# A change to a kernel

A Trainium2 kernel in Tile for eight cores. Each change is traced through the code before it is run; then its result is given, and at the end why.

## The inputs

From the reference program:

~~~python
kernel_name = 'mk_seq_postln_d1_jaxref_r4_d46044'
~~~

The reference program's inputs, by name, type and shape, before any split over the cores:

~~~text
L0_attn_x: bfloat16 [32, 512, 256]
L0_attn_Wq: bfloat16 [256, 256]
L0_attn_Wk: bfloat16 [256, 256]
L0_attn_Wv: bfloat16 [256, 256]
L0_attn_Wf1: bfloat16 [256, 32]
L0_attn_Wf2: bfloat16 [32, 256]
L0_attn_Wbeta: bfloat16 [256, 8]
L0_attn_Wog1: bfloat16 [256, 32]
L0_attn_Wog2: bfloat16 [32, 256]
L0_attn_norm_w: bfloat16 [256]
L0_attn_Wo: bfloat16 [256, 256]
L0_ffn_W: bfloat16 [256, 256]
L0_ffn_b: bfloat16 [256]
L0_ffn_lora_down: bfloat16 [4, 100]
L0_ffn_lora_up: bfloat16 [50, 4]
L0_ffn_down_aux: bfloat16 [100, 256]
L0_ffn_up_aux: bfloat16 [256, 50]
~~~

## The kernel

This version passes the check below.

~~~python
import numpy as np
import ml_dtypes
import concourse.bass as bass
from concourse import mybir
BF = mybir.dt.bfloat16
F32 = mybir.dt.float32
OP = mybir.AluOpType
AF = mybir.ActivationFunctionType
AX = mybir.AxisListType
NSEG = 8
E_CLAMP = 8886110.5
def input_shard_spec():
    return {"L0_attn_x": (("core_a", "core_b", "hbm"), None, None)}
def _consts():
    bf = ml_dtypes.bfloat16
    ident = np.eye(128, dtype=np.float32).astype(bf)
    ones_bd = np.kron(np.eye(4, dtype=np.float32), np.ones((32, 32), np.float32)).astype(bf)
    mc = np.zeros((2, 64, 2, 8, 2, 2, 4), np.float32)
    for b in range(2):
        for cp in range(4):
            for cc in range(2):
                base = cp * 16 + cc * 8
                for ty in range(2):
                    for t in range(8):
                        e = t if ty == 1 else t - 1
                        for r in range(8):
                            if e >= 4 and 4 <= r <= e:
                                mc[b, base + r, cc, t, ty, b, cp] = -1.0
                            if e <= 3 and e < r <= 3:
                                mc[b, base + r, cc, t, ty, b, cp] = 1.0
    mc = mc.reshape(128, 256)
    am = np.zeros((4, 2, 8, 2, 2, 8), np.uint32)
    for cc in range(2):
        for t in range(8):
            am[:, cc, : t + 1, :, cc, t] = 1
    am = am.reshape(128, 16)
    cm = np.zeros((4, 2, 16, 2), np.float32)
    cm[:, 0, :, 0] = 1.0
    cm[:, 1, :, 1] = 1.0
    return ident, ones_bd, mc, am, cm.reshape(128, 2)
def _body(tc, ins, outs, exchange=True, dbg=None):
    nc = tc.nc
    x = ins["L0_attn_x"]
    out = outs[0]
    NS = mybir.DependencyInfo(mybir.DependencyClass.NoSync, mybir.DependencyReason.DATA)
    in_order = [False]
    class Bank:
        def __init__(self, t):
            self.t = t
            self.first = None
        def mm(self, o, lhsT, rhs):
            i = nc.tensor.matmul(o, lhsT, rhs, start=self.first is None, stop=True, skip_group_check=True)
            if self.first is None:
                self.first = i
            elif not in_order[0]:
                tc.add_manual_dep(i.ins, self.first.ins.name, NS, reason="bank start")
            return i
    ident_np, ones_np, mc_np, am_np, cm_np = _consts()
    cm_d = nc.inline_tensor(cm_np, name="c_cm")
    ident_d = nc.inline_tensor(ident_np, name="c_ident")
    ones_d = nc.inline_tensor(ones_np, name="c_ones")
    mc_d = nc.inline_tensor(mc_np, name="c_mc")
    am_d = nc.inline_tensor(am_np, name="c_am")
    from contextlib import ExitStack
    with ExitStack() as es:
        cp_ = es.enter_context(tc.tile_pool(name="const", bufs=1))
        wk = es.enter_context(tc.tile_pool(name="work", bufs=1))
        xp = es.enter_context(tc.tile_pool(name="xin", bufs=5))
        wk2 = es.enter_context(tc.tile_pool(name="work2", bufs=2))
        sm = es.enter_context(tc.tile_pool(name="small", bufs=2))
        gp = es.enter_context(tc.tile_pool(name="pgen", bufs=4, space=bass.MemoryType.PSUM))
        sp = es.enter_context(tc.tile_pool(name="pseq", bufs=1, space=bass.MemoryType.PSUM))
        ident = cp_.tile([128, 128], BF, name="ident")
        ones_bd = cp_.tile([128, 128], BF, name="ones_bd")
        mc = cp_.tile([128, 256], F32, name="mc")
        am = cp_.tile([128, 16], mybir.dt.uint32, name="am")
        cmask = cp_.tile([128, 2], F32, name="cmask")
        xsegs = {}
        def load_x(s):
            xt = xp.tile([128, 2, 256], BF, name="xt")
            xsegs[s] = xt
            for b in range(4):
                nc.sync.dma_start(
                    out=xt[(b % 2) * 64 : (b % 2) * 64 + 64, b // 2, :], in_=x[b, s * 64 : s * 64 + 64, :]
                )
        nc.sync.dma_start(out=ident[:], in_=ident_d[:, :])
        load_x(0)
        wq = cp_.tile([128, 2, 256], BF, name="wq")
        wk_ = cp_.tile([128, 2, 256], BF, name="wk_")
        wv = cp_.tile([128, 2, 256], BF, name="wv")
        wo = cp_.tile([128, 2, 256], BF, name="wo")
        wfg = cp_.tile([128, 2, 64], BF, name="wfg")
        w2 = cp_.tile([64, 256], BF, name="w2")
        wb = cp_.tile([128, 2, 8], BF, name="wb")
        wbe = cp_.tile([128, 2, 8, 32], BF, name="wbe")
        nw = cp_.tile([128, 2], BF, name="nw")
        nc.sync.dma_start(out=wfg[:, :, 0:32], in_=ins["L0_attn_Wf1"][:, :].rearrange("(k p) n -> p k n", p=128))
        nc.sync.dma_start(out=wfg[:, :, 32:64], in_=ins["L0_attn_Wog1"][:, :].rearrange("(k p) n -> p k n", p=128))
        nc.sync.dma_start(out=w2[0:32, :], in_=ins["L0_attn_Wf2"][:, :])
        nc.sync.dma_start(out=w2[32:64, :], in_=ins["L0_attn_Wog2"][:, :])
        nc.sync.dma_start(out=mc[:], in_=mc_d[:, :])
        nc.sync.dma_start(out=wk_[:], in_=ins["L0_attn_Wk"][:, :].rearrange("(k p) n -> p k n", p=128))
        nc.sync.dma_start(out=ones_bd[:], in_=ones_d[:, :])
        nc.sync.dma_start(out=wb[:], in_=ins["L0_attn_Wbeta"][:, :].rearrange("(k p) n -> p k n", p=128))
        nc.sync.dma_start(out=wq[:], in_=ins["L0_attn_Wq"][:, :].rearrange("(k p) n -> p k n", p=128))
        nc.sync.dma_start(out=wv[:], in_=ins["L0_attn_Wv"][:, :].rearrange("(k p) n -> p k n", p=128))
        nc.sync.dma_start(out=am[:], in_=am_d[:, :])
        nc.sync.dma_start(out=cmask[:], in_=cm_d[:, :])
        nc.sync.dma_start(out=wo[:], in_=ins["L0_attn_Wo"][:, :].rearrange("(k p) n -> p k n", p=128))
        with nc.allow_non_contiguous_dma(reason="norm weights on partitions"):
            nc.sync.dma_start(out=nw[:], in_=ins["L0_attn_norm_w"][:].rearrange("(k p) -> p k", p=128))
        load_x(1)
        nc.vector.tensor_copy(wbe[:], wb[:].unsqueeze(3).broadcast_to((128, 2, 8, 32)))
        wbe_f = wbe[:].rearrange("p k h c -> p k (h c)")
        eps6 = cp_.tile([128, 1], F32, name="eps6")
        eps6k = cp_.tile([128, 1], F32, name="eps6k")
        one1 = cp_.tile([128, 1], F32, name="one1")
        nc.vector.memset(eps6[:], 1e-6)
        nc.vector.memset(eps6k[:], 4e-6)
        nc.vector.memset(one1[:], 1.0)
        def zeros(name, shape, n, eng=None):
            ts = []
            for i in range(n):
                t = cp_.tile(shape, BF, name=f"{name}{i}")
                (eng or nc.gpsimd).memset(t[:], 0.0)
                ts.append(t)
            return ts
        vx = zeros("vx", [128, 16, 2, 32], 1, nc.vector)
        tm = zeros("tm", [128, 32, 32], 1, nc.vector)
        ttm = zeros("ttm", [128, 32, 32], 1, nc.vector)
        cbd = zeros("cbd", [128, 4, 32, 32], 1, nc.vector)
        at = zeros("at", [128, 32, 16], 3)
        rsbd = zeros("rsbd", [128, 4, 32, 32], 1)
        tbd = zeros("tbd", [128, 4, 32, 32], 1, nc.vector)
        xrbd = zeros("xrbd", [128, 4, 32, 32], 1)
        ksbd = zeros("ksbd", [128, 4, 32, 32], 1, nc.vector)
        sbd = zeros("sbd", [128, 4, 32, 32], 1)
        wbd = zeros("wbd", [128, 4, 32, 32], 1)
        tbd += zeros("tbdb", [128, 4, 32, 32], 1)
        xrbd += zeros("xrbdb", [128, 4, 32, 32], 1)
        ksbd += zeros("ksbdb", [128, 4, 32, 32], 1)
        for t_ in (tm[0], ttm[0]):
            for i in range(32):
                nc.vector.memset(t_[:, i, i : i + 1], 1.0)
        wet = cp_.tile([128, 2, 256], BF, name="wet")
        wfin = cp_.tile([128, 2, 256], BF, name="wfin")
        ua = cp_.tile([128, 2, 50], BF, name="ua")
        da = cp_.tile([100, 256], BF, name="da")
        ldt = cp_.tile([100, 4], BF, name="ldt")
        lut = cp_.tile([4, 50], BF, name="lut")
        t1 = cp_.tile([4, 256], BF, name="t1")
        t2 = cp_.tile([50, 256], BF, name="t2")
        uat = cp_.tile([50, 256], BF, name="uat")
        brow = cp_.tile([1, 256], BF, name="brow")
        ones1 = cp_.tile([1, 128], BF, name="ones1")
        nwf = cp_.tile([128, 2], F32, name="nwf")
        def setup_ffn():
            nc.sync.dma_start(out=wfin[:], in_=ins["L0_ffn_W"][:, :].rearrange("(k p) n -> p k n", p=128))
            nc.sync.dma_start(out=ua[:], in_=ins["L0_ffn_up_aux"][:, :].rearrange("(k p) n -> p k n", p=128))
            nc.sync.dma_start(out=da[:], in_=ins["L0_ffn_down_aux"][:, :])
            with nc.allow_non_contiguous_dma(reason="small transposed loads"):
                nc.sync.dma_start(out=ldt[:], in_=ins["L0_ffn_lora_down"][:, :].rearrange("r d -> d r"))
                nc.sync.dma_start(out=lut[:], in_=ins["L0_ffn_lora_up"][:, :].rearrange("u r -> r u"))
            nc.sync.dma_start(out=brow[:], in_=ins["L0_ffn_b"][:].rearrange("(o n) -> o n", o=1))
            nc.vector.memset(ones1[:], 1.0)
            p1 = gp.tile([4, 256], F32, name="p1", tag="gen")
            nc.tensor.matmul(p1[:], ldt[:], da[:], start=True, stop=True)
            nc.vector.tensor_copy(t1[:], p1[:])
            p2 = gp.tile([50, 256], F32, name="p2", tag="gen")
            nc.tensor.matmul(p2[:], lut[:], t1[:], start=True, stop=True)
            nc.vector.tensor_copy(t2[:], p2[:])
            p3 = gp.tile([50, 256], BF, name="p3", tag="gen")
            for o in range(2):
                nc.tensor.transpose(p3[:, o * 128 : o * 128 + 128], ua[:, o, :], ident[:])
            nc.vector.tensor_copy(uat[:], p3[:])
            p4 = Bank(gp.tile([128, 2, 256], F32, name="p4", tag="gen"))
            for i in range(2):
                p4.mm(p4.t[:, i, :], t2[:, i * 128 : i * 128 + 128], uat[:])
                for o in range(2):
                    p4.mm(p4.t[:, i, o * 128 : o * 128 + 128], wfin[:, o, i * 128 : i * 128 + 128], ident[:])
            nc.vector.tensor_copy(wet[:], p4.t[:])
            nc.vector.tensor_scalar(nwf[:], nw[:], 0.125, None, OP.mult)
            for g in range(2):
                nc.vector.tensor_scalar(wo[:, g, :], wo[:, g, :], nwf[:, g : g + 1], None, OP.mult)
        state = {}
        def bd(t, u):
            return t[:].rearrange("p h x u -> p (h x) u")[:, :, u]
        def px_transposed(src, name):
            px = gp.tile([128, 2, 256], BF, name=name, tag="gen")
            for p in range(2):
                for h in range(2):
                    nc.tensor.transpose(px[:, h, p * 128 : p * 128 + 128], src[:, p, h * 128 : h * 128 + 128], ident[:])
            return px
        def proj(w, xT):
            b = Bank(gp.tile([128, 512], F32, name="pp", tag="gen"))
            bv = b.t[:].rearrange("p (t g n) -> p g n t", g=2, n=16)
            for g in range(2):
                for kh in range(2):
                    b.mm(bv[:, g], w[:, kh, g * 128 : g * 128 + 128], xT[:, kh, :])
            return b.t
        def tanh_half(p, name, dt=F32, bufs=2):
            th = wk.tile([128, 512], dt, name=name, bufs=bufs)
            nc.scalar.activation(th[:], p[:], AF.Tanh, scale=0.5)
            return th
        def silu2(p, th, o, view=lambda t: t):
            nc.vector.scalar_tensor_tensor(o, view(th[:]), 1.0, view(p[:]), OP.add, OP.mult)
        def t16(t):
            return t[:].rearrange("p (t u) -> p t u", t=16)
        def both(t):
            return t16(t).unsqueeze(2).broadcast_to((128, 16, 2, 32))
        def pre_a(s):
            d = state.setdefault(s, {})
            if 2 <= s + 1 < NSEG:
                load_x(s + 1)
            px = px_transposed(xsegs[s], "px")
            xT = wk.tile([128, 2, 256], BF, name="xT")
            nc.scalar.copy(xT[:], px[:])
            yield
            zb = Bank(gp.tile([64, 256], F32, name="zb", tag="gen"))
            for kh in range(2):
                zb.mm(zb.t[:], wfg[:, kh, :], xT[:, kh, :])
            pk = proj(wk_, xT)
            zT = wk.tile([64, 256], BF, name="zT")
            nc.vector.tensor_copy(zT[:], zb.t[:])
            thk = tanh_half(pk, "th")
            yield
            pv = proj(wv, xT)
            thv = tanh_half(pv, "th")
            k_s = wk.tile([128, 512], BF, name="k_s")
            silu2(pk, thk, k_s[:])
            ksq = wk.tile([128, 512], BF, name="ksq", tag="sq")
            nc.gpsimd.tensor_tensor(ksq[:], k_s[:], k_s[:], OP.mult)
            fb = Bank(gp.tile([128, 2, 256], F32, name="fb", tag="gen"))
            for p in range(2):
                fb.mm(fb.t[:, p, :], zT[0:32, p * 128 : p * 128 + 128], w2[0:32, :])
            ef = wk.tile([128, 512], F32, name="ef")
            nc.scalar.activation(ef[:], fb.t[:].rearrange("p a b -> p (a b)"), AF.Exp, scale=-1.0)
            yield
            vxt = vx[0]
            silu2(pv, thv, vxt[:, :, 1, :], lambda t: t.rearrange("p (t u) -> p t u", t=16))
            nc.vector.tensor_scalar(ef[:], ef[:], E_CLAMP, None, OP.min)
            pbt = proj(wbe_f, xT)
            tb = tanh_half(pbt, "tb", BF, 1)
            pq = proj(wq, xT)
            thq = tanh_half(pq, "th")
            q_s = wk.tile([128, 512], BF, name="q_s")
            ssb = gp.tile([128, 512], F32, name="ssb", tag="gen")
            nc.tensor.matmul(ssb[:], ones_bd[:], ksq[:], start=True, stop=True)
            silu2(pq, thq, q_s[:])
            yield
            lf = wk.tile([128, 2, 256], F32, name="lf")
            nc.scalar.activation(lf[:].rearrange("p a b -> p (a b)"), ef[:], AF.Ln, bias=one1[:])
            lnk = wk.tile([128, 512], F32, name="lnk")
            nc.scalar.activation(lnk[:], ssb[:], AF.Ln, bias=eps6k[:])
            Vs = wk.tile([128, 32, 32], BF, name="Vs", bufs=3)
            nc.vector.transpose(Vs[:], vxt[:].rearrange("p t y u -> p u (t y)"))
            d["Vs"] = Vs
            yield
            rs = wk.tile([128, 512], BF, name="rs")
            nc.scalar.activation(rs[:], lnk[:], AF.Exp, scale=-0.5)
            cbs = []
            for g in range(2):
                cb = Bank(gp.tile([128, 32, 16], F32, name="cb", tag="gen"))
                for p in range(2):
                    cb.mm(cb.t[:, :, p * 8 : p * 8 + 8], lf[:, p, g * 128 : g * 128 + 128], mc[:])
                cbs.append(cb)
            kn = wk.tile([128, 512], BF, name="kn")
            nc.vector.tensor_tensor(kn[:], k_s[:], rs[:], OP.mult)
            yield
            Pt = wk.tile([128, 16, 2, 32], BF, name="Pt")
            It = wk.tile([128, 16, 2, 32], BF, name="It")
            for g in range(2):
                gs = slice(g * 16, g * 16 + 16)
                nc.scalar.activation(It[:, :, :, gs].rearrange("p t y u -> p (t y) u"), cbs[g].t[:], AF.Exp, scale=-1.0)
                nc.scalar.activation(Pt[:, :, :, gs].rearrange("p t y u -> p (t y) u"), cbs[g].t[:], AF.Exp)
            kb = wk.tile([128, 512], BF, name="kb")
            nc.vector.scalar_tensor_tensor(kb[:], tb[:], 1.0, kn[:], OP.add, OP.mult)
            yield
            I0 = sm.tile([128, 2, 32], BF, name="I0")
            P8 = sm.tile([128, 2, 32], BF, name="P8")
            nc.gpsimd.tensor_copy(I0[:], It[:, 0:16:8, 0, :])
            nc.gpsimd.tensor_copy(P8[:], Pt[:, 7:16:8, 1, :])
            D8 = wk2.tile([128, 2, 32], BF, name="D8", bufs=3)
            nc.gpsimd.tensor_tensor(D8[:], P8[:], I0[:], OP.mult)
            d["D8"] = D8
            rq = wk2.tile([128, 48, 32], BF, name="rq")
            cc_ = wk.tile([128, 32, 32], BF, name="cc_")
            nc.vector.tensor_tensor(cc_[:].rearrange("p (t y) u -> p t y u", y=2), both(kn), It[:], OP.mult)
            nc.vector.tensor_tensor(rq[:, 0:32, :].rearrange("p (t y) u -> p t y u", y=2), both(kb), Pt[:], OP.mult)
            nc.vector.tensor_tensor(rq[:, 32:48, :], t16(q_s), Pt[:, :, 1, :], OP.mult)
            gb = Bank(gp.tile([128, 512], F32, name="gb", tag="gen"))
            for g in range(2):
                gb.mm(gb.t[:, g * 256 : g * 256 + 256], w2[32:64, g * 128 : g * 128 + 128], zT[32:64, :])
            d["tg"] = tanh_half(gb.t, "tg", BF, 4)
            d["rq"] = rq
            yield
            for h in range(4):
                nc.sync.dma_start(out=cbd[0][32 * h : 32 * h + 32, h], in_=cc_[32 * h : 32 * h + 32])
            rq0 = wk.tile([128, 32, 32], BF, name="rq0")
            kp = wk.tile([128, 32, 32], BF, name="kp")
            qt = wk2.tile([128, 2, 8, 32], BF, name="qt", bufs=3)
            for c in range(2):
                nc.gpsimd.tensor_tensor(
                    rq0[:, 16 * c : 16 * c + 16], rq[:, 16 * c : 16 * c + 16], I0[:, c : c + 1].broadcast_to((128, 16, 32)), OP.mult
                )
            yield
            Rs = wk2.tile([128, 32, 32], BF, name="Rs")
            nc.vector.transpose(Rs[:].rearrange("p c u -> p u c"), rq0[:].rearrange("p t u -> p u t"))
            for c in range(2):
                nc.gpsimd.tensor_tensor(
                    kp[:, 16 * c : 16 * c + 16], cc_[:, 16 * c : 16 * c + 16], P8[:, c : c + 1].broadcast_to((128, 16, 32)), OP.mult
                )
            yield
            Ks = wk2.tile([128, 32, 32], BF, name="Ks")
            nc.vector.transpose(Ks[:].rearrange("p c u -> p u c"), kp[:].rearrange("p t u -> p u t"))
            for c in range(2):
                nc.gpsimd.tensor_tensor(
                    qt[:, c], rq[:, 32 + 8 * c : 40 + 8 * c], I0[:, c : c + 1].broadcast_to((128, 8, 32)), OP.mult
                )
            d["qt"] = qt
            d.update(Rs=Rs, Ks=Ks)
            yield
        def pre_b(s):
            d = state[s]
            pb = s % 2
            rq = d["rq"]
            Nt = wk.tile([128, 32, 32], BF, name="Nt", tag="nt")
            for j in range(4):
                gbk = Bank(gp.tile([128, 8, 48], F32, name="gbk", tag="gen"))
                for i in range(8):
                    u = j * 8 + i
                    gbk.mm(gbk.t[:, i, :], bd(cbd[0], u), rq[:, :, u])
                nc.scalar.activation(Nt[:, :, j * 8 : j * 8 + 8].rearrange("p t u -> p u t"), gbk.t[:, :, 0:32], AF.Copy, scale=-1.0)
                nc.vector.copy_predicated(
                    at[s % 3][:, j * 8 : j * 8 + 8, :], am[:].unsqueeze(1).broadcast_to((128, 8, 16)), gbk.t[:, :, 32:48]
                )
                if j == 1:
                    for h in range(4):
                        q = slice(32 * h, 32 * h + 32)
                        nc.sync.dma_start(out=rsbd[0][q, h], in_=d["Rs"][q])
                    yield
            for h in range(4):
                q = slice(32 * h, 32 * h + 32)
                nc.sync.dma_start(out=ksbd[pb][q, h], in_=d["Ks"][q])
            yield
            Ni = wk.tile([128, 32, 32], BF, name="Ni")
            nc.vector.transpose(Ni[:], Nt[:])
            T, TT = tm[0], ttm[0]
            def blk(t, r0, c0, step, n, m):
                a = t[:, r0 : r0 + 1, c0 : c0 + 1]
                return bass.AP(a.tensor, a.offset, [list(a.ap[0]), [step * 33, n], [32, m], [1, m]])
            def blkT(t, r0, c0, step, n, m):
                a = t[:, r0 : r0 + 1, c0 : c0 + 1]
                return bass.AP(a.tensor, a.offset, [list(a.ap[0]), [step * 33, n], [1, m], [32, m]])
            def pts(t, r0, c0, step, n):
                a = t[:, r0 : r0 + 1, c0 : c0 + 1]
                return bass.AP(a.tensor, a.offset, [list(a.ap[0]), [step * 33, n]])
            nc.vector.tensor_copy(pts(T, 1, 0, 2, 16), pts(Ni, 1, 0, 2, 16))
            nc.vector.tensor_copy(pts(TT, 0, 1, 2, 16), pts(Ni, 1, 0, 2, 16))
            tmp = wk.tile([128, 1024], BF, name="tmp")
            Yt = wk.tile([128, 128], BF, name="Yt")
            for m in (2, 4, 8):
                n = 16 // m
                st = 2 * m
                t4 = tmp[:, 0 : n * m * m * m].rearrange("p (n i k j) -> p n i k j", n=n, i=m, k=m)
                y3 = Yt[:, 0 : n * m * m].rearrange("p (n k i) -> p n k i", n=n, k=m)
                def prod(a, b, o):
                    for q in range(n):
                        nc.vector.tensor_tensor(
                            t4[:, q],
                            a[:, q].unsqueeze(2).broadcast_to((128, m, m, m)),
                            b[:, q].unsqueeze(1).broadcast_to((128, m, m, m)),
                            OP.mult,
                        )
                    with nc.allow_low_precision(reason="fp32 sums rounded to bf16 operands"):
                        nc.vector.tensor_reduce(o, t4, AX.X, OP.add)
                prod(blk(Ni, m, 0, st, n, m), blk(TT, 0, 0, st, n, m), y3.rearrange("p n k i -> p n i k"))
                if m == 8:
                    yield
                prod(blk(T, m, m, st, n, m), y3, blk(T, m, 0, st, n, m))
                if m < 8:
                    nc.vector.tensor_copy(blkT(TT, 0, m, st, n, m), blk(T, m, 0, st, n, m))
                yield
            Tt = wk.tile([128, 32, 32], BF, name="Tt")
            nc.vector.transpose(Tt[:], T[:])
            for h in range(4):
                q = slice(32 * h, 32 * h + 32)
                nc.sync.dma_start(out=tbd[pb][q, h], in_=Tt[q])
            XRd = wk.tile([128, 32, 32], BF, name="XRd", tag="nt")
            for j in range(2):
                xb = Bank(gp.tile([128, 16, 32], F32, name="xb", tag="gen"))
                for i in range(16):
                    u = j * 16 + i
                    xb.mm(xb.t[:, i, :], bd(rsbd[0], u), Tt[:, :, u])
                us = slice(j * 16, j * 16 + 16)
                nc.scalar.activation(XRd[:, :, us].rearrange("p t u -> p u t"), xb.t[:], AF.Copy, scale=-1.0)
            for h in range(4):
                q = slice(32 * h, 32 * h + 32)
                nc.sync.dma_start(out=xrbd[pb][q, h], in_=XRd[q])
            yield
        def new_Sh():
            return wk2.tile([128, 32, 32], BF, name="Sh")
        cur = {"Sh": new_Sh()}
        nc.vector.memset(cur["Sh"][:, :, 0:8], 0.0)
        def seq_w0(s, c):
            d = state[s]
            wps = Bank(sp.tile([128, 256], F32, name="wps", tag="w", bufs=2))
            for bg in range(8):
                u = bg * 4 + c // 2
                wps.mm(wps.t[:, bg * 32 : bg * 32 + 32], bd(tbd[s % 2], u), d["Vs"][:, u, :])
            cur["wps"] = wps
        def seq(s, c):
            d = state[s]
            pb = s % 2
            j = c % 4
            if c == 0:
                seq_w0(s, c)
            if j == 0:
                cur["Wh"] = wk2.tile([128, 32, 32], BF, name="Wh")
            Sh, Wh, wps = cur["Sh"], cur["Wh"], cur["wps"]
            cpi, cc = c // 2, c % 2
            S = Sh[:, :, j * 8 : j * 8 + 8]
            for bg in range(8):
                u = bg * 4 + cpi
                wps.mm(wps.t[:, bg * 32 : bg * 32 + 32], bd(xrbd[pb], u), S[:, :, bg])
            W = Wh[:, :, j * 8 : j * 8 + 8]
            nc.scalar.activation(
                W.rearrange("p v g -> p g v"), wps.t[:].rearrange("p (g v) -> p g v", v=32), AF.Identity, scale=cmask[:, cc : cc + 1]
            )
            last = s == NSEG - 1 and c == 7
            if not last:
                tmpS = sm.tile([128, 32, 8], F32, name="tmpS")
                p8 = d["D8"][:, cc : cc + 1, cpi : 32 : 4]
                nc.gpsimd.tensor_tensor(tmpS[:], S, p8.broadcast_to((128, 32, 8)), OP.mult)
            yield
            if not last:
                sps = Bank(sp.tile([128, 256], F32, name="sps", tag="s", bufs=1))
                for bg in range(8):
                    u = bg * 4 + cpi
                    sps.mm(sps.t[:, bg * 32 : bg * 32 + 32], bd(ksbd[pb], u), W[:, :, bg])
                if j == 3:
                    cur["Sh"] = new_Sh()
                    So = cur["Sh"][:, :, 0:8]
                else:
                    So = Sh[:, :, j * 8 + 8 : j * 8 + 16]
                nc.vector.tensor_tensor(So, sps.t[:].rearrange("p (g v) -> p v g", v=32), tmpS[:], OP.add)
            if c < 7:
                seq_w0(s, c + 1)
            if j == 3:
                for h in range(4):
                    q = slice(32 * h, 32 * h + 32)
                    nc.sync.dma_start(out=sbd[0][q, h], in_=Sh[q])
                    nc.sync.dma_start(out=wbd[0][q, h], in_=Wh[q])
        def seq_o(s, c):
            d = state[s]
            pb = s % 2
            if c == 0:
                d["oT"] = Bank(sp.tile([128, 8, 8, 8], F32, name="oT", tag="o", bufs=1))
            oT = d["oT"]
            j, cpi, cc = c % 4, c // 2, c % 2
            for bg in range(8):
                u = bg * 4 + cpi
                o = oT.t[:, bg, c, :]
                oT.mm(o, bd(sbd[0], j * 8 + bg), d["qt"][:, cc, :, u])
                oT.mm(o, bd(wbd[0], j * 8 + bg), at[s % 3][:, u, cc * 8 : cc * 8 + 8])
        def lstat(ps, name):
            st = sm.tile([128, 2, 6], F32, name=f"st{name}")
            mv = sm.tile([128, 2, 2], F32, name=f"mv{name}")
            for p in range(2):
                nc.vector.bn_stats(st[:, p, :], ps[:, p, :])
                nc.vector.bn_aggr(mv[:, p, :], st[:, p, :])
            return mv
        def lrstd(mv, name):
            vv = sm.tile([128, 2], F32, name=f"vv{name}")
            rstd = sm.tile([128, 2], F32, name=f"rstd{name}")
            nb = sm.tile([128, 2], F32, name=f"nb{name}")
            tn = sm.tile([128, 2], F32, name=f"tn{name}")
            e = nc.gpsimd
            e.tensor_scalar(vv[:], mv[:, :, 1], 1e-5, None, OP.add)
            e.tensor_scalar(rstd[:].bitcast(mybir.dt.int32), vv[:].bitcast(mybir.dt.int32), -0.5, float(0x5F3759DF), OP.mult, OP.add)
            for _ in range(3):
                e.tensor_tensor(tn[:], rstd[:], rstd[:], OP.mult)
                e.tensor_tensor(tn[:], tn[:], vv[:], OP.mult)
                e.tensor_scalar(tn[:], tn[:], -0.5, 1.5, OP.mult, OP.add)
                e.tensor_tensor(rstd[:], rstd[:], tn[:], OP.mult)
            e.tensor_tensor(nb[:], mv[:, :, 0], rstd[:], OP.mult)
            e.tensor_scalar(nb[:], nb[:], -1.0, None, OP.mult)
            return rstd, nb
        def lapply(ps, o, rstd, nb):
            for p in range(2):
                nc.scalar.activation(o[:, p, :], ps[:, p, :], AF.Identity, bias=nb[:, p : p + 1], scale=rstd[:, p : p + 1])
        def post(s):
            d = state[s]
            y0 = wk2.tile([128, 512], BF, name="y0")
            nc.vector.scalar_tensor_tensor(
                y0[:], d["tg"][:], 1.0, d["oT"].t[:].rearrange("p g c t -> p (g c t)"), OP.add, OP.mult
            )
            ysq = wk.tile([128, 512], BF, name="ysq", tag="sq")
            nc.gpsimd.tensor_tensor(ysq[:], y0[:], y0[:], OP.mult)
            yield
            ssy = gp.tile([128, 512], F32, name="ssy", tag="gen")
            nc.tensor.matmul(ssy[:], ones_bd[:], ysq[:], start=True, stop=True)
            lny = wk.tile([128, 512], F32, name="lny")
            nc.scalar.activation(lny[:], ssy[:], AF.Ln, bias=eps6[:], scale=1.0 / 2048.0)
            yield
            rsy = wk.tile([128, 512], BF, name="rsy")
            nc.scalar.activation(rsy[:], lny[:], AF.Exp, scale=-0.5)
            yn = wk.tile([128, 512], BF, name="yn")
            nc.vector.tensor_tensor(yn[:], y0[:], rsy[:], OP.mult)
            yield
            ab = Bank(gp.tile([128, 2, 256], F32, name="ab", tag="gen"))
            for p in range(2):
                ab.mm(ab.t[:, p, :], ident[:], xsegs[s][:, p, :])
                for g in range(2):
                    ab.mm(ab.t[:, p, :], yn[:, g * 256 + p * 128 : g * 256 + p * 128 + 128], wo[:, g, :])
            mv = lstat(ab.t, "a")
            rstd, nb = lrstd(mv, "a")
            yield
            x1 = wk2.tile([128, 2, 256], BF, name="x1")
            lapply(ab.t, x1, rstd, nb)
            yield
            px = px_transposed(x1, "px1")
            x1T = wk.tile([128, 2, 256], BF, name="x1T")
            nc.scalar.copy(x1T[:], px[:])
            yield
            fb = Bank(gp.tile([128, 2, 256], F32, name="ffb", tag="gen"))
            for p in range(2):
                fb.mm(fb.t[:, p, :], ident[:], x1[:, p, :])
                fb.mm(fb.t[:, p, :], ones1[:], brow[:])
                for h in range(2):
                    fb.mm(fb.t[:, p, :], x1T[:, h, p * 128 : p * 128 + 128], wet[:, h, :])
            mv = lstat(fb.t, "b")
            rstd, nb = lrstd(mv, "b")
            yield
            x2 = wk2.tile([128, 2, 256], BF, name="x2")
            lapply(fb.t, x2, rstd, nb)
            yield
            if exchange:
                every = wk.tile([128, 8, 512], BF, name="every")
                with tc.collective(replica_groups=[list(range(8))], shared_outs=[every[:]], sems=1) as co:
                    (recv,) = co.sems
                    n = co.remote_dma_broadcast_einops(
                        every[:], x2[:].rearrange("p a b -> p (a b)"), remote_sem=recv, repeat="R p f -> S p R f"
                    )
                    co.wait_inc(recv, 16, acquire=[every[:]])
                d["every"] = every
            else:
                for b in range(4):
                    nc.sync.dma_start(
                        out=out[b, s * 64 : s * 64 + 64, :], in_=x2[(b % 2) * 64 : (b % 2) * 64 + 64, b // 2, :]
                    )
            yield
            if exchange:
                for b in range(2):
                    for p in range(2):
                        nc.sync.dma_start(
                            out=out[2 * p + b : 32 : 4, s * 64 : s * 64 + 64, :].rearrange("r t d -> t r d"),
                            in_=every[b * 64 : b * 64 + 64, :, p * 256 : p * 256 + 256],
                        )
            yield
        A_AT = [-3, -2, -1, 0, 1, 2, 3, 4, 5, 6, 7]
        B_AT = [0, 1, 2, 3, 4, 5, 6]
        P_AT = [1, 2, 2, 3, 5, 6, 7, 9, 10, 14]
        O_AT = [4, 4, 5, 5, 8, 8, 9, 9]
        plan = {}
        for s in range(NSEG):
            for stage, at_, base, grp in ((post(s), P_AT, 8 * s + 8, 0), (pre_a(s), A_AT, 8 * s - 16, 1), (pre_b(s), B_AT, 8 * s - 8, 2)):
                for o in at_:
                    plan.setdefault(base + o, []).append((grp, s, stage))
            for c, o in enumerate(O_AT):
                plan.setdefault(8 * s + o, []).append((-1, s, c))
        setup_ffn()
        def filler(items):
            for grp, s, it in items:
                if grp == -1:
                    seq_o(s, it)
                else:
                    next(it)
        E = mybir.EngineType
        in_order[0] = True
        with tc.manual_schedule(engines={E.PE, E.Activation, E.DVE, E.Pool, E.SP}):
            for t in range(min(plan), max(plan) + 1):
                items = sorted(plan.get(t, []), key=lambda i: i[0])
                if 0 <= t < 8 * NSEG:
                    g = seq(t // 8, t % 8)
                    next(g)
                    filler([i for i in items if i[0] <= 0])
                    next(g, None)
                    filler([i for i in items if i[0] > 0])
                else:
                    filler(items)
def kernel(tc, ins, outs):
    _body(tc, ins, outs)
~~~

## The check

Each version is built for the chip and then run in the instruction-level simulator with its race detector on. The run must end, and the outputs must be finite and agree with the reference within bounds. A version can fail by a data race, a semaphore race, a deadlock, NaN or inf, wrong values, a read of memory that it has not written, or a refusal by the build. The simulator fills memory that was never written with NaN and refuses most reads of bytes that still belong to an earlier tile. Tile gives a tile its slot at its first write; tiles of one tag take their slots in the order in which the code first writes them, while other ready work may be reordered; a deadlock over slots is found when the kernel is built.

## Change 1, to the kernel above

~~~diff
--- before.py
+++ after.py
@@ -68,7 +68,7 @@
         xp = es.enter_context(tc.tile_pool(name="xin", bufs=5))
         wk2 = es.enter_context(tc.tile_pool(name="work2", bufs=2))
         sm = es.enter_context(tc.tile_pool(name="small", bufs=2))
-        gp = es.enter_context(tc.tile_pool(name="pgen", bufs=4, space=bass.MemoryType.PSUM))
+        gp = es.enter_context(tc.tile_pool(name="pgen", bufs=5, space=bass.MemoryType.PSUM))
         sp = es.enter_context(tc.tile_pool(name="pseq", bufs=1, space=bass.MemoryType.PSUM))
         ident = cp_.tile([128, 128], BF, name="ident")
         ones_bd = cp_.tile([128, 128], BF, name="ones_bd")
@@ -221,60 +221,64 @@
                 zb.mm(zb.t[:], wfg[:, kh, :], xT[:, kh, :])
             pk = proj(wk_, xT)
             zT = wk.tile([64, 256], BF, name="zT")
-            nc.vector.tensor_copy(zT[:], zb.t[:])
+            nc.scalar.copy(zT[:], zb.t[:])
             thk = tanh_half(pk, "th")
             yield
-            pv = proj(wv, xT)
-            thv = tanh_half(pv, "th")
             k_s = wk.tile([128, 512], BF, name="k_s")
             silu2(pk, thk, k_s[:])
             ksq = wk.tile([128, 512], BF, name="ksq", tag="sq")
             nc.gpsimd.tensor_tensor(ksq[:], k_s[:], k_s[:], OP.mult)
+            yield
             fb = Bank(gp.tile([128, 2, 256], F32, name="fb", tag="gen"))
             for p in range(2):
                 fb.mm(fb.t[:, p, :], zT[0:32, p * 128 : p * 128 + 128], w2[0:32, :])
+            pv = proj(wv, xT)
             ef = wk.tile([128, 512], F32, name="ef")
             nc.scalar.activation(ef[:], fb.t[:].rearrange("p a b -> p (a b)"), AF.Exp, scale=-1.0)
+            thv = tanh_half(pv, "th")
+            yield
+            nc.vector.tensor_scalar(ef[:], ef[:], E_CLAMP, None, OP.min)
+            ssb = gp.tile([128, 512], F32, name="ssb", tag="gen")
+            nc.tensor.matmul(ssb[:], ones_bd[:], ksq[:], start=True, stop=True)
             yield
             vxt = vx[0]
             silu2(pv, thv, vxt[:, :, 1, :], lambda t: t.rearrange("p (t u) -> p t u", t=16))
-            nc.vector.tensor_scalar(ef[:], ef[:], E_CLAMP, None, OP.min)
+            pq = proj(wq, xT)
+            thq = tanh_half(pq, "th")
+            yield
+            q_s = wk.tile([128, 512], BF, name="q_s")
+            silu2(pq, thq, q_s[:])
             pbt = proj(wbe_f, xT)
             tb = tanh_half(pbt, "tb", BF, 1)
-            pq = proj(wq, xT)
-            thq = tanh_half(pq, "th")
-            q_s = wk.tile([128, 512], BF, name="q_s")
-            ssb = gp.tile([128, 512], F32, name="ssb", tag="gen")
-            nc.tensor.matmul(ssb[:], ones_bd[:], ksq[:], start=True, stop=True)
-            silu2(pq, thq, q_s[:])
             yield
             lf = wk.tile([128, 2, 256], F32, name="lf")
             nc.scalar.activation(lf[:].rearrange("p a b -> p (a b)"), ef[:], AF.Ln, bias=one1[:])
             lnk = wk.tile([128, 512], F32, name="lnk")
             nc.scalar.activation(lnk[:], ssb[:], AF.Ln, bias=eps6k[:])
-            Vs = wk.tile([128, 32, 32], BF, name="Vs", bufs=3)
-            nc.vector.transpose(Vs[:], vxt[:].rearrange("p t y u -> p u (t y)"))
-            d["Vs"] = Vs
-            yield
-            rs = wk.tile([128, 512], BF, name="rs")
-            nc.scalar.activation(rs[:], lnk[:], AF.Exp, scale=-0.5)
-            cbs = []
-            for g in range(2):
+            yield
+            def cum(g):
                 cb = Bank(gp.tile([128, 32, 16], F32, name="cb", tag="gen"))
                 for p in range(2):
                     cb.mm(cb.t[:, :, p * 8 : p * 8 + 8], lf[:, p, g * 128 : g * 128 + 128], mc[:])
-                cbs.append(cb)
+                return cb
+            Pt = wk.tile([128, 16, 2, 32], BF, name="Pt")
+            It = wk.tile([128, 16, 2, 32], BF, name="It")
+            def decays(cb, g):
+                gs = slice(g * 16, g * 16 + 16)
+                nc.scalar.activation(It[:, :, :, gs].rearrange("p t y u -> p (t y) u"), cb.t[:], AF.Exp, scale=-1.0)
+                nc.scalar.activation(Pt[:, :, :, gs].rearrange("p t y u -> p (t y) u"), cb.t[:], AF.Exp)
+            rs = wk.tile([128, 512], BF, name="rs")
+            nc.scalar.activation(rs[:], lnk[:], AF.Exp, scale=-0.5)
+            cb0 = cum(0)
+            yield
             kn = wk.tile([128, 512], BF, name="kn")
             nc.vector.tensor_tensor(kn[:], k_s[:], rs[:], OP.mult)
-            yield
-            Pt = wk.tile([128, 16, 2, 32], BF, name="Pt")
-            It = wk.tile([128, 16, 2, 32], BF, name="It")
-            for g in range(2):
-                gs = slice(g * 16, g * 16 + 16)
-                nc.scalar.activation(It[:, :, :, gs].rearrange("p t y u -> p (t y) u"), cbs[g].t[:], AF.Exp, scale=-1.0)
-                nc.scalar.activation(Pt[:, :, :, gs].rearrange("p t y u -> p (t y) u"), cbs[g].t[:], AF.Exp)
+            cb1 = cum(1)
+            decays(cb0, 0)
+            yield
             kb = wk.tile([128, 512], BF, name="kb")
             nc.vector.scalar_tensor_tensor(kb[:], tb[:], 1.0, kn[:], OP.add, OP.mult)
+            decays(cb1, 1)
             yield
             I0 = sm.tile([128, 2, 32], BF, name="I0")
             P8 = sm.tile([128, 2, 32], BF, name="P8")
@@ -283,66 +287,77 @@
             D8 = wk2.tile([128, 2, 32], BF, name="D8", bufs=3)
             nc.gpsimd.tensor_tensor(D8[:], P8[:], I0[:], OP.mult)
             d["D8"] = D8
-            rq = wk2.tile([128, 48, 32], BF, name="rq")
             cc_ = wk.tile([128, 32, 32], BF, name="cc_")
             nc.vector.tensor_tensor(cc_[:].rearrange("p (t y) u -> p t y u", y=2), both(kn), It[:], OP.mult)
-            nc.vector.tensor_tensor(rq[:, 0:32, :].rearrange("p (t y) u -> p t y u", y=2), both(kb), Pt[:], OP.mult)
-            nc.vector.tensor_tensor(rq[:, 32:48, :], t16(q_s), Pt[:, :, 1, :], OP.mult)
             gb = Bank(gp.tile([128, 512], F32, name="gb", tag="gen"))
             for g in range(2):
                 gb.mm(gb.t[:, g * 256 : g * 256 + 256], w2[32:64, g * 128 : g * 128 + 128], zT[32:64, :])
             d["tg"] = tanh_half(gb.t, "tg", BF, 4)
-            d["rq"] = rq
             yield
             for h in range(4):
                 nc.sync.dma_start(out=cbd[0][32 * h : 32 * h + 32, h], in_=cc_[32 * h : 32 * h + 32])
+            kp = wk.tile([128, 32, 32], BF, name="kp")
+            for c in range(2):
+                nc.gpsimd.tensor_tensor(
+                    kp[:, 16 * c : 16 * c + 16], cc_[:, 16 * c : 16 * c + 16], P8[:, c : c + 1].broadcast_to((128, 16, 32)), OP.mult
+                )
+            yield
+            rq = wk2.tile([128, 48, 32], BF, name="rq")
+            nc.vector.tensor_tensor(rq[:, 0:32, :].rearrange("p (t y) u -> p t y u", y=2), both(kb), Pt[:], OP.mult)
+            nc.vector.tensor_tensor(rq[:, 32:48, :], t16(q_s), Pt[:, :, 1, :], OP.mult)
+            d["rq"] = rq
+            yield
+            Ks = wk2.tile([128, 32, 32], BF, name="Ks")
+            nc.vector.transpose(Ks[:].rearrange("p c u -> p u c"), kp[:].rearrange("p t u -> p u t"))
+            d["Ks"] = Ks
             rq0 = wk.tile([128, 32, 32], BF, name="rq0")
-            kp = wk.tile([128, 32, 32], BF, name="kp")
-            qt = wk2.tile([128, 2, 8, 32], BF, name="qt", bufs=3)
             for c in range(2):
                 nc.gpsimd.tensor_tensor(
                     rq0[:, 16 * c : 16 * c + 16], rq[:, 16 * c : 16 * c + 16], I0[:, c : c + 1].broadcast_to((128, 16, 32)), OP.mult
                 )
             yield
+            Vs = wk.tile([128, 32, 32], BF, name="Vs", bufs=3)
+            nc.vector.transpose(Vs[:], vxt[:].rearrange("p t y u -> p u (t y)"))
+            d["Vs"] = Vs
+            yield
             Rs = wk2.tile([128, 32, 32], BF, name="Rs")
             nc.vector.transpose(Rs[:].rearrange("p c u -> p u c"), rq0[:].rearrange("p t u -> p u t"))
-            for c in range(2):
-                nc.gpsimd.tensor_tensor(
-                    kp[:, 16 * c : 16 * c + 16], cc_[:, 16 * c : 16 * c + 16], P8[:, c : c + 1].broadcast_to((128, 16, 32)), OP.mult
-                )
-            yield
-            Ks = wk2.tile([128, 32, 32], BF, name="Ks")
-            nc.vector.transpose(Ks[:].rearrange("p c u -> p u c"), kp[:].rearrange("p t u -> p u t"))
+            d["Rs"] = Rs
+            yield
+            qt = wk2.tile([128, 2, 8, 32], BF, name="qt", bufs=3)
             for c in range(2):
                 nc.gpsimd.tensor_tensor(
                     qt[:, c], rq[:, 32 + 8 * c : 40 + 8 * c], I0[:, c : c + 1].broadcast_to((128, 8, 32)), OP.mult
                 )
             d["qt"] = qt
-            d.update(Rs=Rs, Ks=Ks)
+            for h in range(4):
+                q = slice(32 * h, 32 * h + 32)
+                nc.sync.dma_start(out=rsbd[0][q, h], in_=Rs[q])
             yield
         def pre_b(s):
             d = state[s]
             pb = s % 2
             rq = d["rq"]
             Nt = wk.tile([128, 32, 32], BF, name="Nt", tag="nt")
-            for j in range(4):
-                gbk = Bank(gp.tile([128, 8, 48], F32, name="gbk", tag="gen"))
-                for i in range(8):
-                    u = j * 8 + i
-                    gbk.mm(gbk.t[:, i, :], bd(cbd[0], u), rq[:, :, u])
-                nc.scalar.activation(Nt[:, :, j * 8 : j * 8 + 8].rearrange("p t u -> p u t"), gbk.t[:, :, 0:32], AF.Copy, scale=-1.0)
-                nc.vector.copy_predicated(
-                    at[s % 3][:, j * 8 : j * 8 + 8, :], am[:].unsqueeze(1).broadcast_to((128, 8, 16)), gbk.t[:, :, 32:48]
-                )
-                if j == 1:
+            gb_ = []
+            for j in range(5):
+                if j < 4:
+                    gbk = Bank(gp.tile([128, 8, 48], F32, name="gbk", tag="gen"))
+                    gb_.append(gbk)
+                    for i in range(8):
+                        u = j * 8 + i
+                        gbk.mm(gbk.t[:, i, :], bd(cbd[0], u), rq[:, :, u])
+                    nc.scalar.activation(Nt[:, :, j * 8 : j * 8 + 8].rearrange("p t u -> p u t"), gbk.t[:, :, 0:32], AF.Copy, scale=-1.0)
+                if j > 0:
+                    nc.vector.copy_predicated(
+                        at[s % 3][:, j * 8 - 8 : j * 8, :], am[:].unsqueeze(1).broadcast_to((128, 8, 16)), gb_[j - 1].t[:, :, 32:48]
+                    )
+                if j == 2:
                     for h in range(4):
                         q = slice(32 * h, 32 * h + 32)
-                        nc.sync.dma_start(out=rsbd[0][q, h], in_=d["Rs"][q])
+                        nc.sync.dma_start(out=ksbd[pb][q, h], in_=d["Ks"][q])
+                if j < 4:
                     yield
-            for h in range(4):
-                q = slice(32 * h, 32 * h + 32)
-                nc.sync.dma_start(out=ksbd[pb][q, h], in_=d["Ks"][q])
-            yield
             Ni = wk.tile([128, 32, 32], BF, name="Ni")
             nc.vector.transpose(Ni[:], Nt[:])
             T, TT = tm[0], ttm[0]
@@ -357,6 +372,7 @@
                 return bass.AP(a.tensor, a.offset, [list(a.ap[0]), [step * 33, n]])
             nc.vector.tensor_copy(pts(T, 1, 0, 2, 16), pts(Ni, 1, 0, 2, 16))
             nc.vector.tensor_copy(pts(TT, 0, 1, 2, 16), pts(Ni, 1, 0, 2, 16))
+            yield
             tmp = wk.tile([128, 1024], BF, name="tmp")
             Yt = wk.tile([128, 128], BF, name="Yt")
             for m in (2, 4, 8):
@@ -375,7 +391,7 @@
                     with nc.allow_low_precision(reason="fp32 sums rounded to bf16 operands"):
                         nc.vector.tensor_reduce(o, t4, AX.X, OP.add)
                 prod(blk(Ni, m, 0, st, n, m), blk(TT, 0, 0, st, n, m), y3.rearrange("p n k i -> p n i k"))
-                if m == 8:
+                if m > 2:
                     yield
                 prod(blk(T, m, m, st, n, m), y3, blk(T, m, 0, st, n, m))
                 if m < 8:
@@ -386,6 +402,7 @@
             for h in range(4):
                 q = slice(32 * h, 32 * h + 32)
                 nc.sync.dma_start(out=tbd[pb][q, h], in_=Tt[q])
+            yield
             XRd = wk.tile([128, 32, 32], BF, name="XRd", tag="nt")
             for j in range(2):
                 xb = Bank(gp.tile([128, 16, 32], F32, name="xb", tag="gen"))
@@ -394,6 +411,8 @@
                     xb.mm(xb.t[:, i, :], bd(rsbd[0], u), Tt[:, :, u])
                 us = slice(j * 16, j * 16 + 16)
                 nc.scalar.activation(XRd[:, :, us].rearrange("p t u -> p u t"), xb.t[:], AF.Copy, scale=-1.0)
+                if j == 0:
+                    yield
             for h in range(4):
                 q = slice(32 * h, 32 * h + 32)
                 nc.sync.dma_start(out=xrbd[pb][q, h], in_=XRd[q])
@@ -404,7 +423,7 @@
         nc.vector.memset(cur["Sh"][:, :, 0:8], 0.0)
         def seq_w0(s, c):
             d = state[s]
-            wps = Bank(sp.tile([128, 256], F32, name="wps", tag="w", bufs=2))
+            wps = Bank(sp.tile([128, 256], F32, name="wps", tag="w", bufs=1))
             for bg in range(8):
                 u = bg * 4 + c // 2
                 wps.mm(wps.t[:, bg * 32 : bg * 32 + 32], bd(tbd[s % 2], u), d["Vs"][:, u, :])
@@ -478,13 +497,11 @@
             e = nc.gpsimd
             e.tensor_scalar(vv[:], mv[:, :, 1], 1e-5, None, OP.add)
             e.tensor_scalar(rstd[:].bitcast(mybir.dt.int32), vv[:].bitcast(mybir.dt.int32), -0.5, float(0x5F3759DF), OP.mult, OP.add)
-            for _ in range(3):
+            for _ in range(2):
                 e.tensor_tensor(tn[:], rstd[:], rstd[:], OP.mult)
-                e.tensor_tensor(tn[:], tn[:], vv[:], OP.mult)
-                e.tensor_scalar(tn[:], tn[:], -0.5, 1.5, OP.mult, OP.add)
-                e.tensor_tensor(rstd[:], rstd[:], tn[:], OP.mult)
-            e.tensor_tensor(nb[:], mv[:, :, 0], rstd[:], OP.mult)
-            e.tensor_scalar(nb[:], nb[:], -1.0, None, OP.mult)
+                e.scalar_tensor_tensor(tn[:], tn[:], -0.5, vv[:], OP.mult, OP.mult)
+                e.scalar_tensor_tensor(rstd[:], tn[:], 1.5, rstd[:], OP.add, OP.mult)
+            e.scalar_tensor_tensor(nb[:], mv[:, :, 0], -1.0, rstd[:], OP.mult, OP.mult)
             return rstd, nb
         def lapply(ps, o, rstd, nb):
             for p in range(2):
@@ -505,6 +522,7 @@
             yield
             rsy = wk.tile([128, 512], BF, name="rsy")
             nc.scalar.activation(rsy[:], lny[:], AF.Exp, scale=-0.5)
+            yield
             yn = wk.tile([128, 512], BF, name="yn")
             nc.vector.tensor_tensor(yn[:], y0[:], rsy[:], OP.mult)
             yield
@@ -513,7 +531,9 @@
                 ab.mm(ab.t[:, p, :], ident[:], xsegs[s][:, p, :])
                 for g in range(2):
                     ab.mm(ab.t[:, p, :], yn[:, g * 256 + p * 128 : g * 256 + p * 128 + 128], wo[:, g, :])
+            yield
             mv = lstat(ab.t, "a")
+            yield
             rstd, nb = lrstd(mv, "a")
             yield
             x1 = wk2.tile([128, 2, 256], BF, name="x1")
@@ -529,7 +549,9 @@
                 fb.mm(fb.t[:, p, :], ones1[:], brow[:])
                 for h in range(2):
                     fb.mm(fb.t[:, p, :], x1T[:, h, p * 128 : p * 128 + 128], wet[:, h, :])
+            yield
             mv = lstat(fb.t, "b")
+            yield
             rstd, nb = lrstd(mv, "b")
             yield
             x2 = wk2.tile([128, 2, 256], BF, name="x2")
@@ -558,36 +580,38 @@
                             in_=every[b * 64 : b * 64 + 64, :, p * 256 : p * 256 + 256],
                         )
             yield
-        A_AT = [-3, -2, -1, 0, 1, 2, 3, 4, 5, 6, 7]
-        B_AT = [0, 1, 2, 3, 4, 5, 6]
-        P_AT = [1, 2, 2, 3, 5, 6, 7, 9, 10, 14]
-        O_AT = [4, 4, 5, 5, 8, 8, 9, 9]
+        A_AT = [-6, -4, -3, -2, -1, 0, 1, 2, 5, 6, 7, 10, 11, 13, 14, 15, 16, 17]
+        B_AT = [0, 1, 2, 3, 4, 5, 7, 8, 9, 11, 12, 13, 14]
+        P_AT = [3, 4, 5, 6, 7, 10, 11, 14, 16, 18, 19, 22, 24, 25, 33]
+        O_AT = [9, 10, 11, 12, 17, 17, 18, 18]
+        PER = 16
         plan = {}
         for s in range(NSEG):
-            for stage, at_, base, grp in ((post(s), P_AT, 8 * s + 8, 0), (pre_a(s), A_AT, 8 * s - 16, 1), (pre_b(s), B_AT, 8 * s - 8, 2)):
+            for grp, stage, at_, base in (
+                (0, post(s), P_AT, PER * (s + 1)),
+                (2, pre_a(s), A_AT, PER * (s - 2)),
+                (1, pre_b(s), B_AT, PER * (s - 1)),
+            ):
                 for o in at_:
                     plan.setdefault(base + o, []).append((grp, s, stage))
             for c, o in enumerate(O_AT):
-                plan.setdefault(8 * s + o, []).append((-1, s, c))
+                plan.setdefault(PER * s + o, []).append((3, s, c))
         setup_ffn()
-        def filler(items):
-            for grp, s, it in items:
-                if grp == -1:
-                    seq_o(s, it)
-                else:
-                    next(it)
         E = mybir.EngineType
         in_order[0] = True
         with tc.manual_schedule(engines={E.PE, E.Activation, E.DVE, E.Pool, E.SP}):
+            step = None
             for t in range(min(plan), max(plan) + 1):
-                items = sorted(plan.get(t, []), key=lambda i: i[0])
-                if 0 <= t < 8 * NSEG:
-                    g = seq(t // 8, t % 8)
-                    next(g)
-                    filler([i for i in items if i[0] <= 0])
-                    next(g, None)
-                    filler([i for i in items if i[0] > 0])
-                else:
-                    filler(items)
+                if 0 <= t < PER * NSEG:
+                    if t % 2 == 0:
+                        step = seq(t // PER, t % PER // 2)
+                        next(step)
+                    else:
+                        next(step, None)
+                for grp, s, it in sorted(plan.get(t, []), key=lambda i: i[0]):
+                    if grp == 3:
+                        seq_o(s, it)
+                    else:
+                        next(it)
 def kernel(tc, ins, outs):
     _body(tc, ins, outs)
~~~

### Trace

1. The diff in order.
- `pgen` goes from 4 to 5 buffers (tag `gen`), and later `wps` from 2 to 1.
- `zT` is copied by ScalarE.
- `pre_a` is re-cut: `fb`, `pv`, `ssb`, `pq`, `pbt`, `cb`, `kp`, `rq`, `Ks`, `Vs`, `Rs` and `qt` move, and the `rsbd` DMA moves in.
- `pre_b`: each `copy_predicated` lags one `j`, the `ksbd` DMA sits at j=2, and yields are added.
- `lrstd` does two rounds with `scalar_tensor_tensor` on GpSimd.
- `post` gains yields.
- The plan has period 16, new offsets, a new group order, and `seq` split over even and odd ticks.

2. PSUM total. Before: 4 + 2 + 1 + 1 = 8 banks. After: `gen` 5, `w` 1, `s` 1, `o` 1 = 8 banks of 2 KiB. The largest `gen` tile is [128, 512] fp32, which is 2 KiB, so it fits exactly.

3. Do the yields match the offsets, given that a bare `next(it)` would raise? `pre_a` has 18 yields and A_AT 18 entries. `pre_b` has 4 in the j loop (none at j=4), 1 after the `pts` copies, 1 for m=2, 2 each for m=4 and m=8, 1 after `tbd`, 2 around XRd, making 13; B_AT has 13. `post` has 15 and P_AT 15. `seq` gets one `next` on the even tick and `next(step, None)` on the odd. The counts agree.

4. Time base: tau = tick - 16(s-2). `pre_a` stages run at tau -6..17, `pre_b` at 16, 17, 18, 19, 20, 21, 23, 24, 25, 27, 28, 29, 30, `seq` at 32..47, `seq_o` at 41, 42, 43, 44, 49, 49, 50, 50, `post` at 51 and on. The next segment repeats all of it 16 later. Inside a tick the order is seq, post, `pre_b`, `pre_a`, `seq_o`.

5. Can a `gen` slot be wanted before its holder's last reader is emitted? Live sets by tick modulo 16:
- 0: `pv` and `ssb` held; `px1` comes and goes; `gbk0` joins; `pv` ends before `pq`. At most 3.
- 1: `ssb`, `gbk0`, `pq`, then `gbk1` before `copy_predicated` frees `gbk0`: 4. `pbt` comes after `gbk0` and `pq` are freed.
- 2: `ssb`, `gbk1`, `ffb`, `gbk2`: 4, then `ssb` is freed by `lnk`.
- 3 and 4: `ffb`, `gbk2`, `gbk3`, later `ssy`: 3.
- 5 to 7: `ffb`, `cb0`, `cb1`, with `ab` from 7: 3.
- 10 to 13: `ab` plus `gb`, `px`, `zb`+`pk`, or `pk`+`xb`: 3.
- 14, 15: `ab` ends first in group 0; then `xb`, `fb`, `pv`, `ssb`: 3 at most.
The peak is 4 of 5, so no wait for a slot points forward.

6. `wps` with one bank. `seq_w0(s, c + 1)` writes in the second half of step c, after `nc.scalar.activation(W...` read the old tile in the first half. For c=7 nothing is allocated, and c=0 of the next segment allocates afresh before its own use. Each `Bank` starts anew with `start=True`, so the accumulation bits are cleared in that bank, and only one tile lives there.

7. Single-buffered `pre_a` tiles against the next segment (write, last read, next write):
- `xT` -6, 1, 10.
- `zT` -4, 10 (`gb`), 12.
- `k_s` -3, 6, 13.
- `ef` -2, 2, 14.
- `q_s` 1, 13, 17.
- `kn` 6, 10, 22.
- `Pt` 6, 13, 22.
- `kb` 7, 13, 23.
- `cc_` 10, 11, 26.
- `rq0` 14, 16, 30.
`th` has two slots: `thq` at 0 takes the slot of `thk`, read at -3. All intervals close.

8. `vx[0]` is fixed memory, not rotated. It is written at 0 and transposed into `Vs` at 15; segment s+1 writes it at 16. One tick separates them, and `silu2` is emitted later than the transpose, so Tile orders the overwrite after the read. `q_s` and `zT` were the other tight ones.

9. Tag `sq`: `ksq` occupies ticks 13 to 15 modulo 16, `ysq` 3 to 4. Tag `nt`: `Nt` 16 to 20, `XRd` 29 to 30, next `Nt` 32. Disjoint in both cases.

10. Rotated tiles:
- `Vs` (3): 15, last read 45, reuse 63.
- `qt` (3): 17, 50, 65.
- `D8` (3): 10, 46, 58.
- `tg` (4): 10, 51, 74.
- `xt` (5): loaded at -22, read by `ab` at 55, slot reused at 58. Concretely, `post(0)` builds `ab` at tick 23 and `pre_a(4)` loads x 5 at tick 26.

11. Persistent buffers:
- `cbd` is written at 11, read 16..19, rewritten at 27.
- `rsbd` 17, then 29 and 30, then 33.
- `ksbd[pb]` is written at 18, earlier than before; the last reader from s-2 is its c=6 second half at tau 13 (c=7 makes `sps` at 15 except in the last segment).
- `tbd` 28, `xrbd` 30, first used at 32.
- `at[s % 3]` 17..20, read to 50, rewritten at 65.
`d["Ks"]` is set at 14 and read at 18; `d["rq"]` is set at 13 and read at 16. `rsbd` uses `Rs` set at 16.

12. `sbd` and `wbd` are filled at ticks 7 and 15 of a segment. `seq_o` for c 0..3 runs at 9..12 and for c 4..7 at 17..18, before the next fill at 23. The `oT` bank is written 9..18, read by `y0` at 19, taken again at 25.

13. The lagged loop: j=4 uses `gb_[3]` and slice `24:32`; j=1 uses `gb_[0]` and `0:8`. All 32 columns of `at` are covered, and all of `Nt` is written by j=3, before `Ni`.

14. `lrstd` arithmetic: tn = (r²·-0.5)·v, r = (tn+1.5)·r, the same Newton step. A start about 3% off goes to about 2e-3, then under 1e-5, far below bf16 rounding. `nb` = (mean·-1)·rstd matches. All operands are SBUF tiles, so the PSUM skill page's ban on GpSimd is kept. Whether the builder takes `scalar_tensor_tensor` on GpSimd is not something the Trainium skill says; no line forbids it.

15. `nc.scalar.copy(zT[:], zb.t[:])` reads PSUM and writes bf16 to SBUF; the PSUM page lets ScalarE read there.

16. `every` has one buffer: the collective at post offset 25, output DMAs at 33, next collective at 41. The collective's own lines are untouched.

17. Weighing: no order, slot or lifetime fails. The riskiest access is `vx[0]`, closed by the `Vs` transpose at offset 15 ahead of the write at 16. What remains is the unseen acceptance of the GpSimd operation and the build of the longer schedule. The forecast is a pass.

Verdict before the run: it passes the check (chance of passing: 86 in 100).

### Result

The version was refused by the build.

~~~text
ValueError: I-1784: Engine Pool is invalid for TensorScalarPtr instruction. Must be DVE. A scalar_tensor_tensor runs only on the Vector engine (DVE), and the compiler refuses the program. Use nc.vector.scalar_tensor_tensor
~~~

## Trying a fix

The message says that the build refuses a TensorScalarPtr instruction on engine Pool: `scalar_tensor_tensor` runs only on DVE. In `lrstd` the name `e` is `nc.gpsimd`, and change 1 put three such calls through it: two inside `for _ in range(2)`, which update `tn` and `rstd`, and one that forms `nb`. The version before used only `tensor_tensor` and `tensor_scalar` there, which Pool accepted. Step 14 left the acceptance open and did not settle it. Every other `scalar_tensor_tensor` printed is already issued by `nc.vector`. A repair has to issue all three from DVE. Splitting them again for Pool would undo the fusion, and moving all of `e` would also move the integer seed, which the message does not fault.

~~~diff
--- before.py
+++ after.py
@@ -500,7 +500,7 @@
             for _ in range(2):
                 e.tensor_tensor(tn[:], rstd[:], rstd[:], OP.mult)
-                e.scalar_tensor_tensor(tn[:], tn[:], -0.5, vv[:], OP.mult, OP.mult)
-                e.scalar_tensor_tensor(rstd[:], tn[:], 1.5, rstd[:], OP.add, OP.mult)
-            e.scalar_tensor_tensor(nb[:], mv[:, :, 0], -1.0, rstd[:], OP.mult, OP.mult)
+                nc.vector.scalar_tensor_tensor(tn[:], tn[:], -0.5, vv[:], OP.mult, OP.mult)
+                nc.vector.scalar_tensor_tensor(rstd[:], tn[:], 1.5, rstd[:], OP.add, OP.mult)
+            nc.vector.scalar_tensor_tensor(nb[:], mv[:, :, 0], -1.0, rstd[:], OP.mult, OP.mult)
             return rstd, nb
         def lapply(ps, o, rstd, nb):
~~~

All three fused calls now name the engine that the build demands, with the same arithmetic, tiles and place in the order. Tile adds the waits between Pool's seed and squares and the DVE updates; each waits only on work emitted before it, so no cycle arises, and no memory is added. Two Newton rounds leave an error near 5e-6. The remaining risk is a fault in the long schedule that the refusal hid; the slot and lifetime counts speak against one. Chance of passing: 88 in 100.

The patched version passed the check.

The run confirms that the build takes all three calls on `nc.vector`, and that the longer schedule passes the simulator's checks; it was not run on a chip. The patch cures the fault for the check and keeps the fusion and two rounds. It gives up having `lrstd` wholly on Pool: the chain now crosses between Pool and DVE. "A repair has to issue all three from DVE" is too strong: the unfused Pool steps are another place to mend.

## Why change 1 failed

The rule is the build's, and the message states it: this instruction kind runs on the Vector engine alone, whatever its operands. Before the change `lrstd` was protected because its Pool steps were of kinds that the build accepted, `tensor_tensor` and `tensor_scalar` with immediates. Operand placement, memory and the Newton arithmetic play no part.

On a chip. The build refuses this version, so no program exists and nothing reaches a chip.

The trace in hindsight. Step 14 reached the deciding lines and let them go. It checked that the operands are SBUF tiles, and closed with "no line forbids it". That was taken for permission, though it is no check that the engine accepts the instruction. The printed code gave a warning, not proof: every `scalar_tensor_tensor` before the change was on `nc.vector`. Step 17 did name the operation as a residue, yet left the forecast a pass. The patched version passed, so the rest of the change, which the patch leaves as it was, holds no fault that the check finds there.

A smaller slip is in step 11: it names c=6 at tau 13 as the last reader of `ksbd[pb]` from segment s-2. That segment is never the last one, so its c=7 also makes `sps`, at tau 15, and that is the last reader. The write at 18 still comes after it, so the conclusion stands.

To carry over. When a change fuses elementwise steps on GpSimd into a new instruction kind, check that this kind is allowed on that engine; `scalar_tensor_tensor` is accepted on the Vector engine only, and its absence from every earlier Pool line is a reason for doubt.
